# Fallback verdict moved to GpSimd, last row block accumulated in the word banks, hub rows copied on chip, and the tail of the schedule reordered

A Trainium2 kernel in raw Bass, reviewed for correctness before it was run.

## The reference

~~~python
import numpy as np
import jax
import jax.numpy as jnp
def _softmax(x, axis=-1):
    return jax.nn.softmax(x, axis=axis)
def _gelu(x):
    return jax.nn.gelu(x, approximate=True)
def _silu(x):
    return jax.nn.silu(x)
def _sigmoid(x):
    return jax.nn.sigmoid(x)
def _layernorm(x, axis=-1, eps=1e-05):
    m = jnp.mean(x, axis=axis, keepdims=True)
    v = jnp.var(x, axis=axis, keepdims=True)
    return (x - m) / jnp.sqrt(v + eps)
def _scatter_add(tgt, idx, src, axis=0):
    return tgt.at[idx].add(src)
def _segment_sum(src, seg, n):
    return jax.ops.segment_sum(src, seg, n)
kernel_name = 'mk_adj_preln_d2_adj_r2_287347'
def setup_inputs(seed: int=0):
    np.random.seed(seed)
    _w = jnp.asarray
    def _rec_inputs():
        import jax
        import jax.numpy as jnp
        _gk = jax.random.key(seed)
        x = -0.0005207 + 1.001 * jax.random.normal(jax.random.fold_in(_gk, 1), (4096, 128), jnp.float32)
        _w = (1.0 + jnp.arange(4096, dtype=jnp.float32)) ** (-0.5)
        _w = _w / _w.mean()
        _pij = jnp.clip(0.000488281 * _w[:, None] * _w[None, :], 0.0, 1.0)
        _a = jax.random.uniform(jax.random.fold_in(_gk, 2), (4096, 4096)) < _pij
        _af = _a.astype(jnp.float32)
        adj = _af
        return (x, adj)
    x, adj = _rec_inputs()
    def _L0_gnn_setup():
        import jax, jax.numpy as jnp
        import numpy as np
        NEG_INF = -9000000000000000.0
        NEG_SLOPE = 0.2
        key = jax.random.key(seed)
        k1, k2, k3, k4 = jax.random.split(key, 4)
        N, d_in, d_out = (4096, 128, 128)
        x = jax.random.normal(k1, (N, d_in), dtype=jnp.float32)
        adj = jax.random.randint(k2, (N, N), 0, 2).astype(jnp.float32)
        W = jax.random.normal(k3, (d_in, d_out), dtype=jnp.float32) * (1.0 / np.sqrt(d_in))
        a = jax.random.normal(k4, (2 * d_out,), dtype=jnp.float32) * (1.0 / np.sqrt(2 * d_out))
        return {'x': x, 'adj': adj, 'W': W, 'a': a}
    _L0_gnn_all = _L0_gnn_setup()
    _L0_gnn_in = {k: v for k, v in _L0_gnn_all.items() if k in ('W', 'a')}
    del _L0_gnn_all
    def _L1_gnn_setup():
        import jax, jax.numpy as jnp
        import numpy as np
        N = 4096
        D = 128
        CUTOFF = 1.0
        MU = 1.0
        SIGMA = 0.5
        def sensitivity(r, mu, sigma):
            return jnp.exp(-(1.0 / r - 1.0 / mu) ** 2 / (2.0 * sigma * sigma))
        key = jax.random.key(seed)
        k_z, k_d, k_w = jax.random.split(key, 3)
        z = jax.random.normal(k_z, (N, D), dtype=jnp.float32)
        dist_matrix = jax.random.uniform(k_d, (N, N), dtype=jnp.float32) * 2.0 + 0.05
        W = jax.random.normal(k_w, (D, D), dtype=jnp.float32)
        B = jnp.zeros((D,), dtype=jnp.float32)
        return {'z': z, 'dist_matrix': dist_matrix, 'W': W, 'B': B}
    _L1_gnn_all = _L1_gnn_setup()
    _L1_gnn_in = {k: v for k, v in _L1_gnn_all.items() if k in ('W', 'B')}
    del _L1_gnn_all
    return {'x': x, 'adj': adj, 'L0_gnn_W': _L0_gnn_in['W'], 'L0_gnn_a': _L0_gnn_in['a'], 'L1_gnn_W': _L1_gnn_in['W'], 'L1_gnn_B': _L1_gnn_in['B']}
def reference(x, adj, L0_gnn_W, L0_gnn_a, L1_gnn_W, L1_gnn_B):
    import jax
    import jax.numpy as jnp
    def _L0_gnn_ref(x, adj, W, a):
        import jax, jax.numpy as jnp
        import numpy as np
        NEG_INF = -9000000000000000.0
        NEG_SLOPE = 0.2
        d_out = W.shape[1]
        Wh = x @ W
        e_src = Wh @ a[:d_out]
        e_dst = Wh @ a[d_out:]
        e = jax.nn.leaky_relu(e_src[:, None] + e_dst[None, :], NEG_SLOPE)
        N = Wh.shape[0]
        mask = (adj > 0) | jnp.eye(N, dtype=bool)
        e = jnp.where(mask, e, NEG_INF)
        alpha = jax.nn.softmax(e, axis=1)
        h = alpha @ Wh
        return h
    def _L1_gnn_ref(z, dist_matrix, W, B):
        import jax, jax.numpy as jnp
        import numpy as np
        N = 4096
        D = 128
        CUTOFF = 1.0
        MU = 1.0
        SIGMA = 0.5
        def sensitivity(r, mu, sigma):
            return jnp.exp(-(1.0 / r - 1.0 / mu) ** 2 / (2.0 * sigma * sigma))
        msg = z @ W + B
        sens = sensitivity(dist_matrix, MU, SIGMA)
        weights = jnp.where(dist_matrix < CUTOFF, sens, 0.0)
        return weights @ msg
    h = jnp.maximum(_layernorm(x, axis=-1), 0.0)
    x = x + _L0_gnn_ref(h, adj, L0_gnn_W, L0_gnn_a)
    h = jnp.maximum(_layernorm(x, axis=-1), 0.0)
    x = x + _L1_gnn_ref(h, adj, L1_gnn_W, L1_gnn_B)
    return x
_drawn_inputs = setup_inputs
def setup_inputs(seed=0):
    import zlib
    import numpy as np
    out = dict(_drawn_inputs(seed))
    spreads = {'L1_gnn_B': (0.0, 0.1)}
    factors = {}
    for name, (base, spread) in spreads.items():
        noise = np.random.default_rng([zlib.crc32(name.encode()), seed]).standard_normal(out[name].shape)
        drawn = base * np.exp(spread * noise) if base else spread * noise
        out[name] = jnp.asarray(drawn.astype(out[name].dtype))
    for name, factor in factors.items():
        out[name] = (out[name] * factor).astype(out[name].dtype)
    return out
~~~

## The kernel before

This version passed the check below.

Parts that the change does not touch are left out, as marked.

~~~python
import concourse.bass as bass
from concourse import mybir
from contextlib import ExitStack
REDUCE_MAX = bass.bass_isa.ReduceOp.max
N, D, P = 4096, 128, 128
NB = N // P
SG = 4
HR = N // SG
KB = HR // P
CC = 4
CW = N // CC
HK = 4
CHUNKS = SG * CC * 2
AR = 6
BW = 512
E1 = D + 1
QA, AA, ONE, WH, SS, DD, TW = 0, 1, 2, 3, 131, 132, 133
GW, AQ, GQ = E1 + 1, 0, 1
XO = 8
BPO = NB // XO
MOMENTS_AHEAD = 3
GB = 4
G0_STEPS = 18
G1_STEPS = 6
RECIPROCAL_MAX = 1.0e18
TINY = 1.0e-30
EPS = 1e-5
SLOPE = 0.2
RANGE = 20.0
MASKED = -3.0e38
BELOW_ONE = 1.0 - 2.0 ** -24
EDGE = 4096.0
TAKEN = -1.0
SKIPPED = 8192.0
GE = 8
RING_GROUPS = 4
LANES = 16
STEPS = SG * CC
LAST_PARTS = [(0, 3), (3, 6), (6, KB)]
STORES = SG - 1 + len(LAST_PARTS)
VERDICTS = 6
def segments(n):
    bounds = {P} | {BW * b for b in range(1, N // BW + 1)}
    low, high = P ** 0.5, N ** 0.5
    for i in range(1, n):
        at = int((low + (high - low) * i / n) ** 2) // 8 * 8
        if all(abs(at - b) >= 16 for b in bounds):
# ... lines 48 to 50 left out
SEGMENTS = [segments(n) for n in (21, 14, 11, 10)]
# ... lines 52 to 60 left out
PIECES = [((0, 1, 2, 3), 32, 16, 32), ((4, 5, 6, 7), 24, 16, 16), ((8, 9, 10, 11), 24, 8, 32),
          ((12, 13, 14), 16, 8, 16), ((15,), 8, 0, 16)]
SUPER_OF_PIECE = [steps[0] // CC for steps, _, _, _ in PIECES]
ROUNDS = [slots // GE for _, slots, _, _ in PIECES]
LANE_SLOTS = [own for _, _, own, _ in PIECES]
LANE_GROUPS = [own // GE for own in LANE_SLOTS]
REST = [slots - own for _, slots, own, _ in PIECES]
SHARED_SLOTS = [shared for _, _, _, shared in PIECES]
SHARED_ROUNDS = [shared // 8 for shared in SHARED_SLOTS]
TURNS = [KB * shared // 32 for shared in SHARED_SLOTS]
FIRST_GROUP = [sum(LANE_GROUPS[:n]) + n for n in range(len(PIECES))]
GROUPS = sum(LANE_GROUPS) + len(PIECES)
PIECE_OF_GROUP = [n for n, own in enumerate(LANE_GROUPS) for _ in range(own + 1)]
SUPER_OF_GROUP = [SUPER_OF_PIECE[n] for n in PIECE_OF_GROUP]
IS_SHARED = [g == FIRST_GROUP[n] + LANE_GROUPS[n] for g, n in enumerate(PIECE_OF_GROUP)]
ROWS_OF_GROUP = [TURNS[n] if IS_SHARED[g] else GE for g, n in enumerate(PIECE_OF_GROUP)]
LAST_TURNS = ROWS_OF_GROUP[-1]
MAX_LANE = max(LANE_SLOTS)
MAX_SLOTS = max(slots for _, slots, _, _ in PIECES)
MERGE_COL, SHARED_COL = 64, 192
# ... lines 81 to 86 left out
NCAND = max(len(piece_segments(n)) for n in range(len(PIECES))) * 8
DVE_CHECKED = [0, 1, 2, 4, 6, 10, 11, 14, 18, 20, 22, 26, 28]
ACT_CHECKED = [i for i in range(CHUNKS) if i not in DVE_CHECKED]
CLEARED = 6
CLEANED = [i for i in range(CHUNKS) if is_diagonal(i) and i != CLEARED]
NVC, NAC = len(DVE_CHECKED), len(ACT_CHECKED)
CHECK_LATE = {22: 22, 27: 26, 29: 28}
SCAN_AT = {2 * n + 2: n for n in range(STEPS - 1)}
PICK_AT = {8: 0, 16: 1, 24: 2, 30: 3}
DECODE_AT = {9: 0, 17: 1, 25: 2, 31: 3}
DECODE_SHARED_AT = {10: 0, 18: 1, 26: 2}
QUAD_SCORES_AT, PAIR_SCORES_AT = 2, 4
HUB_ORDER = [2, 3, 4, 5, 6, 7, 0, 1]
HUB_AT = {6: [0], 7: [1], 9: [2, 3], 10: [4], 11: [5, 6], 12: [7]}
HUB_ROWS_AT = 14
SPREAD_HUB_AT = 16
ROW_SCORES_AT = {9: [(1, 0), (1, 1)], 18: [(2, 0)], 19: [(2, 1)], 22: [(3, 0)], 23: [(3, 1)]}
ROW_WEIGHTS_AT = {10: [(1, 0), (1, 1)], 19: [(2, 0)], 20: [(2, 1)], 23: [(3, 0)]}
ROW_WEIGHTS_AMID = {23: (3, 1)}
WEIGH_AT = {13: 0, 17: 1, 18: 2, 21: 3, 25: 4, 26: 5, 28: 6, 31: 7}
SCATTER_AT = {14: 0, 17: 1, 19: 2, 22: 3, 26: 4, 27: 5, 31: 6}
PLACE_AT = {8: 0}
PLACE_BEHIND = {15: 1, 23: 2}
PLACE_SHARED_AT = {9: 0, 16: 1, 24: 2, 30: 3}
PLACE_LATE_AT = 29
ADD_COLUMNS_AT = {13: 0, 21: 1, 29: 2}
EPILOGUE_AT = {20: 0, 28: 1}
OWN_WEIGHTS_AT = {8: 0, 17: 1, 22: 2, CHUNKS: 3}
ADD_OWN_AT = {13: 0, 21: 1, 30: 2}
def gnn_program(nc, x, adj, w0, a0, w1, b1, out):
    fp32, bf16, fp8, i32, u32 = (mybir.dt.float32, mybir.dt.bfloat16, mybir.dt.float8e4, mybir.dt.int32,
                                 mybir.dt.uint32)
    ALU, ACT, AX = mybir.AluOpType, mybir.ActivationFunctionType, mybir.AxisListType
    adj_chunks = adj.rearrange("(s h k p) (c n) -> s c h p k n", s=SG, h=2, k=HK, p=P, n=CW)
    adj_tiles = adj.rearrange("(s p k) n -> s k p n", p=P, k=KB)
# ... lines 122 to 124 left out
    table = nc.dram_tensor("node_table", (N, GW), fp32, kind="Internal").ap()
    table_supers = table.rearrange("(s p k) c -> s p k c", s=SG, p=P, k=KB)
    ctx = ExitStack()
    with ctx:
        def sb(name, shape, dt=fp32):
            return ctx.enter_context(nc.sbuf_tensor(name, shape, dt))
        def sem(name):
            return ctx.enter_context(nc.semaphore(name))
# ... lines 133 to 208 left out
        edge_w = sb("edge_w", [P, GE, KB])
        full = sb("full", [P, len(PIECES), 3])
        bad_v = sb("bad_v", [P, NVC])
        signs = sb("signs", [P, NAC])
        sizes = sb("sizes", [P, NAC])
        excess = sb("excess", [P, NAC])
        verdicts = sb("verdicts", [P, 3])
        rden = sb("rden", [P, KB])
        ends = sb("ends", [P, 4])
        ends_all = sb("ends_all", [P, 4])
        neg_dmax = sb("neg_dmax", [P, 1])
        end_max = sb("end_max", [P, 1])
        good = sb("good", [P, 1])
        bad = sb("bad", [P, NAC + 1])
        flag = sb("flag", [P, 1], i32)
        s_tile = sb("s_tile", [P, 1])
        top = sb("top", [P, 1])
        top_s = sb("top_s", [P, 1])
        top_l = sb("top_l", [P, 1])
        neg_top = sb("neg_top", [P, 1])
# ... lines 229 to 256 left out
            return bass.AP(slot.tensor, slot.offset + i % 2 * HK * P, [list(slot.ap[0]), [CW + P, HK], [1, P]])
        bank = [ctx.enter_context(nc.psum_tensor(f"bank{n}", [P, 512], fp32)) for n in range(8)]
        def col_weights(s):
            return hub_w[:, :, :, :].rearrange("p a b i -> p (a b) i") if s == 2 else col_w[:, :, :]
        def word_bank(step, half):
            return bank[2 * (step % 2) + half]
        def acc_of(t):
            return bank[4 + t // 3][:, t % 3 * E1:(t % 3 + 1) * E1]
        w_loaded, a_loaded, hub_whe_loaded = sem("w_loaded"), sem("a_loaded"), sem("hub_whe_loaded")
        aq_set, rows_scaled, rows_scaled_v, first_stored = (
            sem(n) for n in ("aq_set", "rows_scaled", "rows_scaled_v", "first_stored"))
        x_loaded = [sem(f"x_loaded{o}") for o in range(XO)]
        adj_ready = [sem(f"adj_ready{c}") for c in range(AR)]
        small_set, ident_set, mask_step, masks_set, code_set, tail_set = (
            sem(n) for n in ("small_set", "ident_set", "mask_step", "masks_set", "code_set", "tail_set"))
        w0T_done, w0T_copied, wa_done, wa_copied = (
            sem(n) for n in ("w0T_done", "w0T_copied", "wa_done", "wa_copied"))
# ... lines 274 to 299 left out
        shared_set, s_by_quad_set, quads_done, r_quad_set, merged, shared_cand_set, shared_picked, shared_removed = (
            sem(n) for n in ("shared_set", "s_by_quad_set", "quads_done", "r_quad_set", "merged", "shared_cand_set",
                             "shared_picked", "shared_removed"))
        shared_placed_set, shared_seen, shared_done, shared_step, shared_index_set, shared_on_set = (
            sem(n) for n in ("shared_placed_set", "shared_seen", "shared_done", "shared_step", "shared_index_set",
                             "shared_on_set"))
        verdict_step, scalar_judged, bad_reduced, flag_set = (
            sem(n) for n in ("verdict_step", "scalar_judged", "bad_reduced", "flag_set"))
        g_x, g_w1, g_b1, g_ones, g_loaded, g_diag, g_drow, g_drow_set = (
            sem(n) for n in ("g_x", "g_w1", "g_b1", "g_ones", "g_loaded", "g_diag", "g_drow", "g_drow_set"))
        g0_vec, g0_exp, g0_tr, g0_ev, g0_mm, g0_std, g0_h2tr, g0_h2T, g0_msg = (
            sem(n) for n in ("g0_vec", "g0_exp", "g0_tr", "g0_ev", "g0_mm", "g0_std", "g0_h2tr",
                             "g0_h2T", "g0_msg"))
        g1_loaded, g1_vec, g1_act, g1_tr, g1_ev, g1_mm, g1_row_free = (
# ... lines 314 to 318 left out
        def _(sp):
# ... lines 320 to 330 left out
            for i in range(AR, CHUNKS):
# ... lines 332 to 337 left out
                if old in DVE_CHECKED:
                    sp.wait_ge(checked_v, DVE_CHECKED.index(old) + 1)
                else:
                    sp.wait_ge(checked_a, ACT_CHECKED.index(old) + 1)
# ... lines 342 to 344 left out
            for n, (lo, hi) in enumerate(LAST_PARTS):
                sp.wait_ge(part_finished, n + 1)
                sp.dma_start(out_supers[SG - 1][:, lo:hi, :],
                             x_sb[:, (SG - 1) * KB + lo:(SG - 1) * KB + hi, :]).then_inc(stored, 16)
            sp.wait_ge(flag_set, 1)
            general = sp.value_load(flag[0:1, 0:1])
            with sp.If(general != 0):
# ... lines 352 to 383 left out
        def _(pool):
            nc.gpsimd.memset(eps_t[:, :], EPS).then_inc(small_set, 1)
            nc.gpsimd.memset(below_one[:, :], BELOW_ONE).then_inc(small_set, 1)
            nc.gpsimd.memset(minus_one[:, :], -1.0).then_inc(small_set, 1)
            pool.wait_ge(ident_set, 1)
            nc.gpsimd.tensor_scalar(offdiag[:, :], ident[:, :], -1.0, 1.0, ALU.mult, ALU.add).then_inc(code_set, 1)
            nc.gpsimd.tensor_copy(ident_bf[:, :], ident[:, :]).then_inc(code_set, 1)
            for k in range(KB):
                nc.gpsimd.tensor_scalar(pack_w[:, k, :], ident[:, :], EDGE * 2 ** k, None, ALU.mult).then_inc(code_set, 1)
            pool.wait_ge(code_set, KB + 2)
            nc.gpsimd.tensor_scalar(codes[0:32, :].rearrange("p (a b) -> p a b", a=16),
                                    iota[0:32, 0:16].rearrange("p (a o) -> p a o", o=1).broadcast_to([32, 16, 32]),
                                    32.0, None, ALU.mult).then_inc(code_set, 1)
            pool.wait_ge(code_set, KB + 3)
            nc.gpsimd.tensor_scalar(codes[32:64, :].rearrange("p (a b) -> p a b", a=16),
                                    iota[32:64, 0:32].rearrange("p (o b) -> p o b", o=1).broadcast_to([32, 16, 32]),
                                    1.0, None, ALU.mult).then_inc(code_set, 1)
            pool.wait_ge(code_set, KB + 4)
            nc.gpsimd.memset(codes[64:128, :], 1.0).then_inc(code_set, 1)
            pool.wait_ge(code_set, KB + 5)
            nc.gpsimd.memset(code_w[0:64, :, :], 1.0 / 32).then_inc(code_set, 1)
            pool.wait_ge(code_set, KB + 6)
            for b in range(N // BW):
                nc.gpsimd.memset(code_w[64:128, b, :], float(BW * b // 64)).then_inc(code_set, 1)
            pool.wait_ge(code_set, KB + 6 + N // BW)
            for k in range(KB):
                nc.gpsimd.memset(bit_mask[:, k:k + 1], 1 << (12 + k)).then_inc(tail_set, 1)
                nc.gpsimd.memset(shared_mask[:, k:k + 1], 1 << (14 + k)).then_inc(tail_set, 1)
            nc.gpsimd.memset(full[:, :, :], 0.0).then_inc(tail_set, 1)
            nc.gpsimd.memset(whe[:, :, ONE], 1.0).then_inc(tail_set, 1)
            pool.wait_ge(ends_step, 4)
            nc.gpsimd.partition_all_reduce(ends_all[:, :], ends[:, :], P,
                                           REDUCE_MAX).then_inc(ends_reduced, 1)
            pool.wait_ge(aq_set, 1)
            pool.wait_ge(qa_set, 1)
            pool.wait_ge(tail_set, 2 * KB + 2)
            pool.wait_ge(whe_done, 2 * XO)
            def scale_rows(s):
                blocks = slice(s * KB, (s + 1) * KB)
                nc.gpsimd.tensor_tensor(scaled[:, blocks, GQ:GQ + E1], whe[:, blocks, ONE:ONE + E1],
                                        whe[:, blocks, QA:QA + 1].broadcast_to([P, KB, E1]),
                                        ALU.mult).then_inc(rows_scaled, 1)
            def store_rows(s, stored_rows):
                pool.dma_start(table_supers[s], scaled[:, s * KB:(s + 1) * KB, :]).then_inc(stored_rows, 16)
            scale_rows(0)
            pool.wait_ge(rows_scaled, 1)
            store_rows(0, first_stored)
            scale_rows(SG - 1)
            pool.wait_ge(rows_scaled, 2)
            store_rows(SG - 1, table_stored)
            for s in range(1, SG - 1):
                pool.wait_ge(rows_scaled_v, s)
                store_rows(s, table_stored)
            pool.wait_ge(first_stored, 16)
            pool.dma_start(hub_whe[:, :], table[0:P, :]).then_inc(hub_whe_loaded, 16)
            pool.wait_ge(table_stored, 16 * (SG - 1))
            for g in range(GROUPS):
                n = PIECE_OF_GROUP[g]
                if IS_SHARED[g]:
                    pool.wait_ge(shared_index_set, n + 1)
                elif g == FIRST_GROUP[n]:
                    pool.wait_ge(index_set, n + 1)
                if g >= RING_GROUPS:
                    pool.wait_ge(scattered, g - RING_GROUPS + 1)
                for t in range(ROWS_OF_GROUP[g]):
                    at = (g - FIRST_GROUP[n]) * GE + t
                    row_of = shared_index[:, n % 2, t:t + 1] if IS_SHARED[g] else index[:, n % 3, at:at + 1]
                    pool.indirect_dma_start(
                        out=rows[:, g % RING_GROUPS * GE + t, :], out_offset=None, in_=table,
                        in_offset=bass.IndirectOffsetOnAxis(ap=row_of.bitcast(u32), axis=0),
                        bounds_check=N - 1, oob_is_err=False).then_inc(
                            last_gathered[t] if g == GROUPS - 1 else gathered[g % RING_GROUPS], 16)
            pool.wait_ge(checked_a, NAC)
            nc.gpsimd.tensor_scalar(excess[:, :], sizes[:, :], 2.0, None, ALU.mult).then_inc(scalar_judged, 1)
            pool.wait_ge(scalar_judged, 1)
            nc.gpsimd.tensor_tensor(excess[:, :], excess[:, :], signs[:, :], ALU.add).then_inc(scalar_judged, 1)
            pool.wait_ge(scalar_judged, 2)
            nc.gpsimd.tensor_scalar(bad[:, 0:NAC], excess[:, :], float(HK * CW), 0.5, ALU.is_equal,
                                    ALU.is_lt).then_inc(scalar_judged, 1)
        @block.tensor
        def _(pe):
            pe.wait_ge(ident_set, 1)
            pe.wait_ge(w_loaded, 16)
            nc.tensor.transpose(bank[7][:, 0:D], w0_sb[:, 0:D], ident[:, :]).then_inc(w0T_done, 1)
            pe.wait_ge(w0T_copied, 1)
            pe.wait_ge(a_loaded, 16)
            nc.tensor.matmul(bank[6][:, 0:2], w0T, a_sb[:, :], start=True, stop=True).then_inc(wa_done, 1)
            def transpose_h(n):
                pe.wait_ge(hn_done, n + 1)
# ... lines 473 to 574 left out
            def hub_group(m):
# ... lines 576 to 582 left out
                last.then_inc(hub_added, 1)
            def place(n):
                to = bank[4] if n == 0 else bank[7]
                if n == 0:
# ... lines 587 to 601 left out
                if LANE_GROUPS[n]:
# ... lines 603 to 606 left out
                    last.then_inc(words_done, 1)
            def place_shared(n):
                to = bank[4] if n == 0 else bank[7]
                if LANE_GROUPS[n]:
# ... lines 611 to 613 left out
                nc.tensor.matmul(to[:, SHARED_COL:SHARED_COL + TURNS[n]], shared_placed[:, :], turns[:, :],
                                 start=True, stop=True, skip_group_check=True).then_inc(shared_done, 1)
            def quad_scores(pair):
                if pair:
# ... lines 618 to 620 left out
                nc.tensor.matmul(bank[7][:, :], same_pair if pair else same_quad,
                                 s_by_quad.rearrange("p (h o n) -> p o h n", h=2, o=2)[:, pair, :, :],
                                 start=True, stop=True).then_inc(quads_done, 1)
            def add_columns(s):
                pe.wait_ge(col_w_set, 2 * s + 2)
                pe.wait_ge(hub_square_clear, 1)
                pe.wait_ge(hub_whe_loaded, 16)
                if s == 0:
                    pe.wait_ge(r_rows_set, 4)
                    pe.wait_ge(r_slots_set, 1)
                    pe.wait_ge(shared_on_set, 1)
                else:
                    pe.wait_ge(acc_read, s)
                weights = col_weights(s)
                for t in range(KB):
                    last = nc.tensor.matmul(acc_of(t), weights[:, t, :], hub_whe[:, GQ:GQ + E1], start=(t % 3 == 0),
                                            stop=True, skip_group_check=True)
                last.then_inc(col_added, 1)
            def add_own(s):
                pe.wait_ge(own_w_set, s + 1)
                for t in range(KB):
                    last = nc.tensor.matmul(acc_of(t), own_w[:, t, :], whe[:, s * KB + t, ONE:ONE + E1], start=False,
                                            stop=True, skip_group_check=True)
                last.then_inc(own_added, 1)
            def scatter_turn(g, t):
                whole = ROWS_OF_GROUP[g] == GE
                turn = t if whole else t // 2
                at = t if whole else half_at(t)
                return nc.tensor.matmul(acc_of(t), spread[:, g % 2, at * KB:(at + 1) * KB, :],
                                        rows[:, g % RING_GROUPS * GE + turn, GQ:GQ + E1], start=False, stop=True,
                                        skip_group_check=True)
            def scatter(g):
                pe.wait_ge(gathered[g % RING_GROUPS], gathered_upto(g))
                pe.wait_ge(spread_set, g + 1)
                for t in range(KB):
                    last = scatter_turn(g, t)
                last.then_inc(scattered, 1)
            def count_bad():
                pe.wait_ge(verdict_step, VERDICTS)
                pe.wait_ge(scalar_judged, 3)
                pe.wait_ge(shared_on_set, len(PIECES))
                nc.tensor.matmul(bank[7][0:1, 0:NAC + 1], whe[:, 0, ONE:ONE + 1], bad[:, :], start=True,
                                 stop=True).then_inc(bad_reduced, 1)
            def scatter_last(e):
                pe.wait_ge(last_gathered[e], 16)
                pe.wait_ge(part_spread, e + 1)
                for t in (2 * e, 2 * e + 1):
                    last = scatter_turn(GROUPS - 1, t)
                last.then_inc(part_scattered, 1)
            def spread_hub():
                pe.wait_ge(hub_rows_set, 1)
                where = ident[:, :].rearrange("p (m t) -> p t m", t=KB)
                for t in range(KB):
                    last = nc.tensor.matmul(acc_of(t)[0:P // KB, :], where[:, t, :], hub_rows, start=False,
                                            stop=True, skip_group_check=True)
                last.then_inc(hub_spread, 1)
            transpose_h(0)
            pe.wait_ge(wa_copied, 1)
            for n in range(XO):
                if n + 1 < XO:
# ... lines 681 to 687 left out
            for i in range(CHUNKS):
# ... lines 689 to 701 left out
                for m in HUB_AT.get(i - 1, ()):
                    hub_group(m)
                if i == SPREAD_HUB_AT:
                    spread_hub()
                if i in ADD_COLUMNS_AT:
                    add_columns(ADD_COLUMNS_AT[i])
                if i == PLACE_LATE_AT:
                    place(3)
                if i in ADD_OWN_AT:
                    add_own(ADD_OWN_AT[i])
                for s, half in ROW_SCORES_AT.get(i, ()):
                    row_scores(s, half)
                if i in SCATTER_AT:
                    scatter(SCATTER_AT[i])
                if i in PLACE_SHARED_AT:
                    place_shared(PLACE_SHARED_AT[i])
                if i in PLACE_BEHIND:
                    place(PLACE_BEHIND[i])
            place(4)
            scatter(7)
            place_shared(4)
            add_columns(SG - 1)
            add_own(SG - 1)
            scatter(8)
            scatter(9)
            scatter_last(0)
            scatter_last(1)
            scatter_last(2)
            scatter_last(3)
            count_bad()
            def general_transposes(tr, ev, t):
                for n in range(8):
# ... lines 734 to 739 left out
                    last.then_inc(tr, 1)
            pe.wait_ge(flag_set, 1)
            general = pe.value_load(flag[0:1, 0:1])
            with pe.If(general != 0):
                pe.wait_ge(g_ones, 1)
                for n in range(8):
                    pe.wait_ge(g_diag, n + 1)
                    if n >= 2:
                        pe.wait_ge(g_drow_set, n - 1)
                    nc.tensor.matmul(bank[n % 2][:, :], ones, g_diag_d, start=True, stop=True).then_inc(g_drow, 1)
                pe.wait_ge(g_drow_set, 8)
                pe.wait_ge(g_w1, 16)
                with pe.Fori(0, NB) as t:
# ... lines 753 to 759 left out
                    pe.wait_ge(g0_vec, G0_STEPS * t + G0_STEPS - 1)
                    nc.tensor.transpose(bank[5][:, 0:P], h2, ident[:, :]).then_inc(g0_h2tr, 1)
                    pe.wait_ge(g0_h2T, t + 1)
                    nc.tensor.matmul(bank[6][:, 0:D], h2T, w1_sb,
                                     start=True, stop=True).then_inc(g0_msg, 1)
                pe.wait_ge(g0_vec, G0_STEPS * NB)
                with pe.Fori(0, NB) as t:
# ... lines 767 to 918 left out
        def _(dve):
# ... lines 920 to 1067 left out
            def decode_shared(n):
                w = TURNS[n]
                source = (bank[4] if n == 0 else bank[7])[:, SHARED_COL:SHARED_COL + w]
                def step(ins):
                    ins.then_inc(shared_step, 1)
                dve.wait_ge(shared_done, n + 1)
                if n:
# ... lines 1075 to 1124 left out
                    bit_mask[:, :].rearrange("p (o k) -> p o k", o=1).broadcast_to([P, w, KB]),
                    ALU.bitwise_and).then_inc(decode_step, 1)
                dve.wait_ge(decode_step, 3 * n + 3)
                nc.vector.tensor_scalar(bits[:, n % 3, 0:w, :], bits_i[:, n % 3, 0:w, :], 0.0, None,
                                        ALU.is_gt).then_inc(bits_set, 1)
            def weigh(g):
                n, s = PIECE_OF_GROUP[g], SUPER_OF_GROUP[g]
                at, w = g % RING_GROUPS * GE, ROWS_OF_GROUP[g]
                mine = slice((g - FIRST_GROUP[n]) * GE, (g - FIRST_GROUP[n] + 1) * GE)
                if g == 0:
                    dve.wait_ge(r_slots_set, 1)
                    dve.wait_ge(r_quad_set, 3)
                if IS_SHARED[g]:
# ... lines 1138 to 1149 left out
                if g >= 1:
                    dve.wait_ge(spread_set, g)
                nc.vector.tensor_tensor(weight, r_of, rows[:, at:at + w, AQ:AQ + 1].broadcast_to([P, w, per]),
                                        ALU.max).then_inc(weight_step, 1)
                dve.wait_ge(weight_step, 2 * g + 1)
                nc.vector.tensor_tensor(weight, weight, on, ALU.mult).then_inc(weight_step, 1)
                dve.wait_ge(weight_step, 2 * g + 2)
                if g >= 2:
                    dve.wait_ge(scattered, g - 1)
                if not IS_SHARED[g]:
                    nc.vector.tensor_tensor(
                        spread[:, g % 2, :, :],
                        edge_w[:, :, :].rearrange("p e (k o) -> p (e k) o", o=1).broadcast_to([P, GE * KB, LANES]),
# ... lines 1163 to 1218 left out
            def column(i):
                s, _, h = chunk(i)
                weights = col_weights(s)
                if h == 0:
                    dve.wait_ge(r_rows_set, 2 * s + 2)
                    if s == 0:
                        dve.wait_ge(hub_whe_loaded, 16)
                    elif s == 2:
                        dve.wait_ge(hub_spread, 1)
# ... lines 1228 to 1238 left out
                nc.vector.scalar_tensor_tensor(half[:, :, first:HK, :], r_half[:, :, first:HK, :], hub_whe[:, AQ:AQ + 1],
                                               turned[:, :, first:HK, :], ALU.max, ALU.mult).then_inc(col_w_set, 1)
            def epilogue(s):
                dve.wait_ge(scattered, max(g for g in range(GROUPS) if SUPER_OF_GROUP[g] == s) + 1)
                if s == 0:
                    dve.wait_ge(hub_spread, 1)
                for n, (lo, hi) in enumerate(LAST_PARTS):
                    sums = bank[4 + n][:, 0:(hi - lo) * E1].rearrange("p (t e) -> p t e", e=E1)
                    if s:
                        dve.wait_ge(acc_read, s)
                    nc.vector.reciprocal(rden[:, lo:hi], sums[:, :, 0]).then_inc(epilogue_step, 1)
                for n, (lo, hi) in enumerate(LAST_PARTS):
                    dve.wait_ge(epilogue_step, 3 * s + n + 1)
                    for t in range(lo, hi):
                        own = x_sb[:, s * KB + t, :]
                        last = nc.vector.scalar_tensor_tensor(own, acc_of(t)[:, 1:E1], rden[:, t:t + 1], own, ALU.mult,
                                                              ALU.add)
                last.then_inc(acc_read, 1)
            def finish_last(n):
                lo, hi = LAST_PARTS[n]
                dve.wait_ge(part_scattered, (hi + 1) // 2)
                dve.wait_ge(own_added, SG)
                dve.wait_ge(acc_read, SG - 1)
                sums = bank[4 + n][:, 0:(hi - lo) * E1].rearrange("p (t e) -> p t e", e=E1)
                nc.vector.reciprocal(rden[:, lo:hi], sums[:, :, 0]).then_inc(part_inverse, 1)
                dve.wait_ge(part_inverse, n + 1)
                for t in range(lo, hi):
                    own = x_sb[:, (SG - 1) * KB + t, :]
                    last = nc.vector.scalar_tensor_tensor(own, acc_of(t)[:, 1:E1], rden[:, t:t + 1], own, ALU.mult, ALU.add)
                last.then_inc(part_finished, 1)
            def judge_early():
                def verdict(ins, n):
                    ins.then_inc(verdict_step, 1)
                    dve.wait_ge(verdict_step, n)
                dve.wait_ge(checked_v, NVC)
                dve.wait_ge(full_seen, len(PIECES))
                dve.wait_ge(shared_seen, len(PIECES))
                dve.wait_ge(end_max_set, 1)
                nc.vector.tensor_reduce(verdicts[:, 1:2], bad_v[:, :], AX.X, ALU.max).then_inc(verdict_step, 1)
                verdict(nc.vector.tensor_reduce(verdicts[:, 2:3], full[:, :, :].rearrange("p s n -> p (s n)"), AX.X, ALU.max), 2)
                verdict(nc.vector.tensor_scalar(verdicts[:, 1:2], verdicts[:, 1:2], 0.0, None, ALU.is_le), 3)
                verdict(nc.vector.tensor_scalar(verdicts[:, 2:3], verdicts[:, 2:3], EDGE, verdicts[:, 1:2],
                                                ALU.is_lt, ALU.mult), 4)
                verdict(nc.vector.tensor_scalar(good[:, :], end_max[:, :], RANGE, verdicts[:, 2:3],
                                                ALU.is_le, ALU.mult), 5)
                verdict(nc.vector.tensor_scalar(bad[:, NAC:NAC + 1], good[:, :], 0.5, None, ALU.is_lt), 6)
            def set_flag():
                dve.wait_ge(bad_reduced, 1)
                nc.vector.tensor_reduce(flag[0:1, :], bank[7][0:1, 0:NAC + 1], AX.X, ALU.max).then_inc(flag_set, 1)
            moments(0)
            dve.wait_ge(w0T_done, 1)
            nc.vector.tensor_copy(w0T, bank[7][:, 0:D]).then_inc(w0T_copied, 1)
            moments(1)
            dve.wait_ge(wa_done, 1)
            nc.vector.tensor_copy(w0_sb[:, D:D + 2], bank[6][:, 0:2]).then_inc(wa_copied, 1)
# ... lines 1294 to 1300 left out
            nc.vector.tensor_reduce(kq_of_m[:, :, :], ident[:, :].rearrange("p (k q c) -> p k c q", k=KB, q=HK), AX.X,
                                    ALU.add).then_inc(shared_set, 1)
            nc.vector.tensor_reduce(quad_of_m[:, :], lane_of_m[:, :].rearrange("p (q c) -> p q c", q=HK), AX.X,
                                    ALU.add).then_inc(mask_step, 1)
            nc.vector.tensor_reduce(quad_of_e[:, :], ident[:, :].rearrange("p (q j) -> p q j", q=HK), AX.X,
                                    ALU.add).then_inc(shared_set, 1)
            nc.vector.tensor_reduce(hq_of_e[:, :], ident[:, :].rearrange("p (x j) -> p x j", x=2 * HK), AX.X,
                                    ALU.add).then_inc(mask_step, 1)
            nc.vector.tensor_reduce(quad_of_tq[:, :], ident[0:32, 0:32].rearrange("p (t q) -> p q t", q=HK), AX.X,
                                    ALU.add).then_inc(mask_step, 1)
            nc.vector.tensor_reduce(turn_of_tq[:, :], ident[0:32, 0:32].rearrange("p (t q) -> p t q", q=HK), AX.X,
                                    ALU.add).then_inc(shared_set, 1)
            nc.vector.tensor_reduce(pair_of_tq[:, :], ident[0:32, 0:32].rearrange("p (u x) -> p x u", u=HK), AX.X,
                                    ALU.add).then_inc(mask_step, 1)
            nc.vector.tensor_reduce(half_of_tq[:, :], ident[0:32, 0:32].rearrange("p (u x) -> p u x", u=HK), AX.X,
                                    ALU.add).then_inc(shared_set, 1)
            nc.vector.tensor_scalar(own_lane[:, :, :].rearrange("p c (t q) -> p c t q", t=KB),
                                    ident[:, :].rearrange("p (q c t) -> p c t q", q=HK, c=HK), float(HK), None,
# ... lines 1319 to 1329 left out
            for n, (col, op, neg) in enumerate(((DD, ALU.max, False), (DD, ALU.min, True),
                                                (SS, ALU.max, False), (SS, ALU.min, True))):
                nc.vector.tensor_reduce(ends[:, n:n + 1], whe[:, :, col], AX.X, op, negate=neg).then_inc(ends_step, 1)
            nc.vector.tensor_tensor(sd_sum[:, :], whe[:, :, SS], whe[:, :, DD], ALU.add).then_inc(sd_set, 1)
            nc.vector.tensor_tensor(s_by_bit.rearrange("p (n k) -> p n k", k=KB),
                                    whe[:, :, SS:SS + 1].broadcast_to([P, NB, KB]),
# ... lines 1336 to 1342 left out
            dve.wait_ge(ends_reduced, 1)
            nc.vector.tensor_scalar(neg_dmax[:, :], ends_all[:, 0:1], -1.0, None, ALU.mult).then_inc(dmax_set, 1)
            nc.vector.tensor_reduce(end_max[:, :], ends_all[:, :], AX.X, ALU.max).then_inc(end_max_set, 1)
            for i in range(2, CHUNKS):
                if i in CLEANED and i < 2 * CC + 2:
# ... lines 1348 to 1381 left out
                    hub(m)
                if i in WEIGH_AT:
                    weigh(WEIGH_AT[i])
                if i in EPILOGUE_AT:
                    epilogue(EPILOGUE_AT[i])
            decode_shared(3)
            scan(STEPS - 1)
            pick(4)
            pick_shared(4)
            judge_early()
            epilogue(2)
            decode_shared(4)
            weigh(8)
            weigh(9)
            weigh_last(0)
            weigh_last(1)
            weigh_last(2)
            finish_last(0)
# ... lines 1400 to 1402 left out
            set_flag()
            dve.wait_ge(flag_set, 1)
            general = dve.value_load(flag[0:1, 0:1])
            with dve.If(general != 0):
# ... lines 1407 to 1417 left out
                with dve.Fori(0, NB) as t:
                    def step(ins, n):
                        ins.then_inc(g0_vec, 1)
                        dve.wait_ge(g0_vec, G0_STEPS * t + n)
                    dve.wait_ge(g_loaded, t * 16 + 16)
# ... lines 1423 to 1441 left out
                    step(nc.vector.bn_stats(stats[:, 0, :], x1_tile), 13)
                    nc.vector.tensor_scalar(x_sb[:, bass.ds(t, 1), :], x1_tile, 1.0, None, ALU.mult).then_inc(g0_vec, 1)
                    step(nc.vector.bn_aggr(mv[:, 0, :], stats[:, 0, :]), 15)
                    dve.wait_ge(g0_std, t + 1)
# ... lines 1446 to 1473 left out
_INS = ["x", "adj", "L0_gnn_W", "L0_gnn_a", "L1_gnn_W", "L1_gnn_B"]
def kernel(**inputs):
# ... lines 1476 to 1480 left out
    for name in _INS:
        a = np.ascontiguousarray(inputs[name])
        arrays[f"in_{name}"] = a
        args.append(nc.dram_tensor(f"in_{name}", a.shape, mybir.dt.from_np(a.dtype), kind="ExternalInput").ap())
    args.append(nc.dram_tensor("out_0", (N, D), mybir.dt.float32, kind="ExternalOutput").ap())
# ... lines 1486 to 1488 left out
~~~

## The change

The change shortens the tail of the graph-attention kernel. The last block of rows accumulates in PSUM banks 0 to 2, which the edge-word scans have finished with, so its column sums need not wait for the previous block's epilogue. The checks that choose the general path become separate columns of `bad`, computed on GpSimd and summed by one matmul, which takes `judge_early` off VectorE. Hub rows are copied straight from `scaled` in SBUF instead of through the DRAM table, and the last place, weigh and scatter steps are reordered around the final scan.

~~~diff
--- before.py
+++ after.py
@@ -37,9 +37,9 @@
 LANES = 16
 STEPS = SG * CC
 LAST_PARTS = [(0, 3), (3, 6), (6, KB)]
 STORES = SG - 1 + len(LAST_PARTS)
-VERDICTS = 6
+JUDGED = 6
 def segments(n):
     bounds = {P} | {BW * b for b in range(1, N // BW + 1)}
     low, high = P ** 0.5, N ** 0.5
     for i in range(1, n):
@@ -89,8 +89,10 @@
 ACT_CHECKED = [i for i in range(CHUNKS) if i not in DVE_CHECKED]
 CLEARED = 6
 CLEANED = [i for i in range(CHUNKS) if is_diagonal(i) and i != CLEARED]
 NVC, NAC = len(DVE_CHECKED), len(ACT_CHECKED)
+NFULL = 3 * len(PIECES)
+BAD_V, BAD_FULL, BAD_END, NBAD = NAC, NAC + NVC, NAC + NVC + NFULL, NAC + NVC + NFULL + 1
 CHECK_LATE = {22: 22, 27: 26, 29: 28}
 SCAN_AT = {2 * n + 2: n for n in range(STEPS - 1)}
 PICK_AT = {8: 0, 16: 1, 24: 2, 30: 3}
 DECODE_AT = {9: 0, 17: 1, 25: 2, 31: 3}
@@ -102,18 +104,17 @@
 SPREAD_HUB_AT = 16
 ROW_SCORES_AT = {9: [(1, 0), (1, 1)], 18: [(2, 0)], 19: [(2, 1)], 22: [(3, 0)], 23: [(3, 1)]}
 ROW_WEIGHTS_AT = {10: [(1, 0), (1, 1)], 19: [(2, 0)], 20: [(2, 1)], 23: [(3, 0)]}
 ROW_WEIGHTS_AMID = {23: (3, 1)}
-WEIGH_AT = {13: 0, 17: 1, 18: 2, 21: 3, 25: 4, 26: 5, 28: 6, 31: 7}
-SCATTER_AT = {14: 0, 17: 1, 19: 2, 22: 3, 26: 4, 27: 5, 31: 6}
+WEIGH_AT = {13: 0, 17: 1, 18: 2, 21: 3, 25: 4, 26: 5, 28: 6}
+SCATTER_AT = {14: 0, 17: 1, 19: 2, 22: 3, 26: 4, 27: 5, 30: 6}
 PLACE_AT = {8: 0}
-PLACE_BEHIND = {15: 1, 23: 2}
+PLACE_BEHIND = {15: 1, 23: 2, 29: 3}
 PLACE_SHARED_AT = {9: 0, 16: 1, 24: 2, 30: 3}
-PLACE_LATE_AT = 29
-ADD_COLUMNS_AT = {13: 0, 21: 1, 29: 2}
+ADD_COLUMNS_AT = {13: 0, 21: 1, 28: 2}
 EPILOGUE_AT = {20: 0, 28: 1}
 OWN_WEIGHTS_AT = {8: 0, 17: 1, 22: 2, CHUNKS: 3}
-ADD_OWN_AT = {13: 0, 21: 1, 30: 2}
+ADD_OWN_AT = {13: 0, 21: 1, 29: 2}
 def gnn_program(nc, x, adj, w0, a0, w1, b1, out):
     fp32, bf16, fp8, i32, u32 = (mybir.dt.float32, mybir.dt.bfloat16, mybir.dt.float8e4, mybir.dt.int32,
                                  mybir.dt.uint32)
     ALU, ACT, AX = mybir.AluOpType, mybir.ActivationFunctionType, mybir.AxisListType
@@ -211,16 +212,14 @@
         bad_v = sb("bad_v", [P, NVC])
         signs = sb("signs", [P, NAC])
         sizes = sb("sizes", [P, NAC])
         excess = sb("excess", [P, NAC])
-        verdicts = sb("verdicts", [P, 3])
         rden = sb("rden", [P, KB])
         ends = sb("ends", [P, 4])
         ends_all = sb("ends_all", [P, 4])
         neg_dmax = sb("neg_dmax", [P, 1])
         end_max = sb("end_max", [P, 1])
-        good = sb("good", [P, 1])
-        bad = sb("bad", [P, NAC + 1])
+        bad = sb("bad", [P, NBAD])
         flag = sb("flag", [P, 1], i32)
         s_tile = sb("s_tile", [P, 1])
         top = sb("top", [P, 1])
         top_s = sb("top_s", [P, 1])
@@ -259,13 +258,14 @@
         def col_weights(s):
             return hub_w[:, :, :, :].rearrange("p a b i -> p (a b) i") if s == 2 else col_w[:, :, :]
         def word_bank(step, half):
             return bank[2 * (step % 2) + half]
-        def acc_of(t):
-            return bank[4 + t // 3][:, t % 3 * E1:(t % 3 + 1) * E1]
+        def acc_bank(s, n):
+            return bank[n if s == SG - 1 else 4 + n]
+        def acc_of(s, t):
+            return acc_bank(s, t // 3)[:, t % 3 * E1:(t % 3 + 1) * E1]
         w_loaded, a_loaded, hub_whe_loaded = sem("w_loaded"), sem("a_loaded"), sem("hub_whe_loaded")
-        aq_set, rows_scaled, rows_scaled_v, first_stored = (
-            sem(n) for n in ("aq_set", "rows_scaled", "rows_scaled_v", "first_stored"))
+        aq_set, rows_scaled, rows_scaled_v = (sem(n) for n in ("aq_set", "rows_scaled", "rows_scaled_v"))
         x_loaded = [sem(f"x_loaded{o}") for o in range(XO)]
         adj_ready = [sem(f"adj_ready{c}") for c in range(AR)]
         small_set, ident_set, mask_step, masks_set, code_set, tail_set = (
             sem(n) for n in ("small_set", "ident_set", "mask_step", "masks_set", "code_set", "tail_set"))
@@ -302,10 +302,9 @@
                              "shared_picked", "shared_removed"))
         shared_placed_set, shared_seen, shared_done, shared_step, shared_index_set, shared_on_set = (
             sem(n) for n in ("shared_placed_set", "shared_seen", "shared_done", "shared_step", "shared_index_set",
                              "shared_on_set"))
-        verdict_step, scalar_judged, bad_reduced, flag_set = (
-            sem(n) for n in ("verdict_step", "scalar_judged", "bad_reduced", "flag_set"))
+        judged, bad_reduced, flag_set = (sem(n) for n in ("judged", "bad_reduced", "flag_set"))
         g_x, g_w1, g_b1, g_ones, g_loaded, g_diag, g_drow, g_drow_set = (
             sem(n) for n in ("g_x", "g_w1", "g_b1", "g_ones", "g_loaded", "g_diag", "g_drow", "g_drow_set"))
         g0_vec, g0_exp, g0_tr, g0_ev, g0_mm, g0_std, g0_h2tr, g0_h2T, g0_msg = (
             sem(n) for n in ("g0_vec", "g0_exp", "g0_tr", "g0_ev", "g0_mm", "g0_std", "g0_h2tr",
@@ -422,22 +421,22 @@
                 blocks = slice(s * KB, (s + 1) * KB)
                 nc.gpsimd.tensor_tensor(scaled[:, blocks, GQ:GQ + E1], whe[:, blocks, ONE:ONE + E1],
                                         whe[:, blocks, QA:QA + 1].broadcast_to([P, KB, E1]),
                                         ALU.mult).then_inc(rows_scaled, 1)
-            def store_rows(s, stored_rows):
-                pool.dma_start(table_supers[s], scaled[:, s * KB:(s + 1) * KB, :]).then_inc(stored_rows, 16)
+            def store_rows(s):
+                pool.dma_start(table_supers[s], scaled[:, s * KB:(s + 1) * KB, :]).then_inc(table_stored, 16)
             scale_rows(0)
             pool.wait_ge(rows_scaled, 1)
-            store_rows(0, first_stored)
+            pool.dma_start(hub_whe[:, :], scaled[0:P // KB, 0:KB, :]).then_inc(hub_whe_loaded, 16)
+            store_rows(0)
             scale_rows(SG - 1)
             pool.wait_ge(rows_scaled, 2)
-            store_rows(SG - 1, table_stored)
+            store_rows(SG - 1)
             for s in range(1, SG - 1):
                 pool.wait_ge(rows_scaled_v, s)
-                store_rows(s, table_stored)
-            pool.wait_ge(first_stored, 16)
-            pool.dma_start(hub_whe[:, :], table[0:P, :]).then_inc(hub_whe_loaded, 16)
-            pool.wait_ge(table_stored, 16 * (SG - 1))
+                store_rows(s)
+            pool.wait_ge(hub_whe_loaded, 16)
+            pool.wait_ge(table_stored, 16 * SG)
             for g in range(GROUPS):
                 n = PIECE_OF_GROUP[g]
                 if IS_SHARED[g]:
                     pool.wait_ge(shared_index_set, n + 1)
@@ -452,15 +451,25 @@
                         out=rows[:, g % RING_GROUPS * GE + t, :], out_offset=None, in_=table,
                         in_offset=bass.IndirectOffsetOnAxis(ap=row_of.bitcast(u32), axis=0),
                         bounds_check=N - 1, oob_is_err=False).then_inc(
                             last_gathered[t] if g == GROUPS - 1 else gathered[g % RING_GROUPS], 16)
+            pool.wait_ge(end_max_set, 1)
+            nc.gpsimd.tensor_scalar(bad[:, BAD_END:BAD_END + 1], end_max[:, :], RANGE, 0.5, ALU.is_le,
+                                    ALU.is_lt).then_inc(judged, 1)
+            pool.wait_ge(checked_v, NVC)
+            nc.gpsimd.tensor_scalar(bad[:, BAD_V:BAD_V + NVC], bad_v[:, :], 0.0, 0.5, ALU.is_le,
+                                    ALU.is_lt).then_inc(judged, 1)
+            pool.wait_ge(full_seen, len(PIECES))
+            pool.wait_ge(shared_seen, len(PIECES))
+            nc.gpsimd.tensor_scalar(bad[:, BAD_FULL:BAD_FULL + NFULL], full[:, :, :].rearrange("p s n -> p (s n)"),
+                                    EDGE, 0.5, ALU.is_lt, ALU.is_lt).then_inc(judged, 1)
             pool.wait_ge(checked_a, NAC)
-            nc.gpsimd.tensor_scalar(excess[:, :], sizes[:, :], 2.0, None, ALU.mult).then_inc(scalar_judged, 1)
-            pool.wait_ge(scalar_judged, 1)
-            nc.gpsimd.tensor_tensor(excess[:, :], excess[:, :], signs[:, :], ALU.add).then_inc(scalar_judged, 1)
-            pool.wait_ge(scalar_judged, 2)
+            nc.gpsimd.tensor_scalar(excess[:, :], sizes[:, :], 2.0, None, ALU.mult).then_inc(judged, 1)
+            pool.wait_ge(judged, 4)
+            nc.gpsimd.tensor_tensor(excess[:, :], excess[:, :], signs[:, :], ALU.add).then_inc(judged, 1)
+            pool.wait_ge(judged, 5)
             nc.gpsimd.tensor_scalar(bad[:, 0:NAC], excess[:, :], float(HK * CW), 0.5, ALU.is_equal,
-                                    ALU.is_lt).then_inc(scalar_judged, 1)
+                                    ALU.is_lt).then_inc(judged, 1)
         @block.tensor
         def _(pe):
             pe.wait_ge(ident_set, 1)
             pe.wait_ge(w_loaded, 16)
@@ -628,26 +637,28 @@
                 if s == 0:
                     pe.wait_ge(r_rows_set, 4)
                     pe.wait_ge(r_slots_set, 1)
                     pe.wait_ge(shared_on_set, 1)
-                else:
+                elif s < SG - 1:
                     pe.wait_ge(acc_read, s)
                 weights = col_weights(s)
                 for t in range(KB):
-                    last = nc.tensor.matmul(acc_of(t), weights[:, t, :], hub_whe[:, GQ:GQ + E1], start=(t % 3 == 0),
+                    if s == SG - 1 and t in (0, 6):
+                        pe.wait_ge(scanned, 2 * (STEPS - 1) + t // 6)
+                    last = nc.tensor.matmul(acc_of(s, t), weights[:, t, :], hub_whe[:, GQ:GQ + E1], start=(t % 3 == 0),
                                             stop=True, skip_group_check=True)
                 last.then_inc(col_added, 1)
             def add_own(s):
                 pe.wait_ge(own_w_set, s + 1)
                 for t in range(KB):
-                    last = nc.tensor.matmul(acc_of(t), own_w[:, t, :], whe[:, s * KB + t, ONE:ONE + E1], start=False,
+                    last = nc.tensor.matmul(acc_of(s, t), own_w[:, t, :], whe[:, s * KB + t, ONE:ONE + E1], start=False,
                                             stop=True, skip_group_check=True)
                 last.then_inc(own_added, 1)
             def scatter_turn(g, t):
                 whole = ROWS_OF_GROUP[g] == GE
                 turn = t if whole else t // 2
                 at = t if whole else half_at(t)
-                return nc.tensor.matmul(acc_of(t), spread[:, g % 2, at * KB:(at + 1) * KB, :],
+                return nc.tensor.matmul(acc_of(SUPER_OF_GROUP[g], t), spread[:, g % 2, at * KB:(at + 1) * KB, :],
                                         rows[:, g % RING_GROUPS * GE + turn, GQ:GQ + E1], start=False, stop=True,
                                         skip_group_check=True)
             def scatter(g):
                 pe.wait_ge(gathered[g % RING_GROUPS], gathered_upto(g))
@@ -655,12 +666,11 @@
                 for t in range(KB):
                     last = scatter_turn(g, t)
                 last.then_inc(scattered, 1)
             def count_bad():
-                pe.wait_ge(verdict_step, VERDICTS)
-                pe.wait_ge(scalar_judged, 3)
+                pe.wait_ge(judged, JUDGED)
                 pe.wait_ge(shared_on_set, len(PIECES))
-                nc.tensor.matmul(bank[7][0:1, 0:NAC + 1], whe[:, 0, ONE:ONE + 1], bad[:, :], start=True,
+                nc.tensor.matmul(bank[7][0:1, 0:NBAD], whe[:, 0, ONE:ONE + 1], bad[:, :], start=True,
                                  stop=True).then_inc(bad_reduced, 1)
             def scatter_last(e):
                 pe.wait_ge(last_gathered[e], 16)
                 pe.wait_ge(part_spread, e + 1)
@@ -670,9 +680,9 @@
             def spread_hub():
                 pe.wait_ge(hub_rows_set, 1)
                 where = ident[:, :].rearrange("p (m t) -> p t m", t=KB)
                 for t in range(KB):
-                    last = nc.tensor.matmul(acc_of(t)[0:P // KB, :], where[:, t, :], hub_rows, start=False,
+                    last = nc.tensor.matmul(acc_of(0, t)[0:P // KB, :], where[:, t, :], hub_rows, start=False,
                                             stop=True, skip_group_check=True)
                 last.then_inc(hub_spread, 1)
             transpose_h(0)
             pe.wait_ge(wa_copied, 1)
@@ -704,24 +714,22 @@
                 if i == SPREAD_HUB_AT:
                     spread_hub()
                 if i in ADD_COLUMNS_AT:
                     add_columns(ADD_COLUMNS_AT[i])
-                if i == PLACE_LATE_AT:
-                    place(3)
                 if i in ADD_OWN_AT:
                     add_own(ADD_OWN_AT[i])
                 for s, half in ROW_SCORES_AT.get(i, ()):
                     row_scores(s, half)
+                if i in PLACE_SHARED_AT:
+                    place_shared(PLACE_SHARED_AT[i])
                 if i in SCATTER_AT:
                     scatter(SCATTER_AT[i])
-                if i in PLACE_SHARED_AT:
-                    place_shared(PLACE_SHARED_AT[i])
                 if i in PLACE_BEHIND:
                     place(PLACE_BEHIND[i])
+            add_columns(SG - 1)
             place(4)
+            place_shared(4)
             scatter(7)
-            place_shared(4)
-            add_columns(SG - 1)
             add_own(SG - 1)
             scatter(8)
             scatter(9)
             scatter_last(0)
@@ -1127,8 +1135,11 @@
                 dve.wait_ge(decode_step, 3 * n + 3)
                 nc.vector.tensor_scalar(bits[:, n % 3, 0:w, :], bits_i[:, n % 3, 0:w, :], 0.0, None,
                                         ALU.is_gt).then_inc(bits_set, 1)
             def weigh(g):
+                edge_weights(g)
+                spread_weights(g)
+            def edge_weights(g):
                 n, s = PIECE_OF_GROUP[g], SUPER_OF_GROUP[g]
                 at, w = g % RING_GROUPS * GE, ROWS_OF_GROUP[g]
                 mine = slice((g - FIRST_GROUP[n]) * GE, (g - FIRST_GROUP[n] + 1) * GE)
                 if g == 0:
@@ -1152,8 +1163,10 @@
                 nc.vector.tensor_tensor(weight, r_of, rows[:, at:at + w, AQ:AQ + 1].broadcast_to([P, w, per]),
                                         ALU.max).then_inc(weight_step, 1)
                 dve.wait_ge(weight_step, 2 * g + 1)
                 nc.vector.tensor_tensor(weight, weight, on, ALU.mult).then_inc(weight_step, 1)
+            def spread_weights(g):
+                w = ROWS_OF_GROUP[g]
                 dve.wait_ge(weight_step, 2 * g + 2)
                 if g >= 2:
                     dve.wait_ge(scattered, g - 1)
                 if not IS_SHARED[g]:
@@ -1242,50 +1255,35 @@
                 dve.wait_ge(scattered, max(g for g in range(GROUPS) if SUPER_OF_GROUP[g] == s) + 1)
                 if s == 0:
                     dve.wait_ge(hub_spread, 1)
                 for n, (lo, hi) in enumerate(LAST_PARTS):
-                    sums = bank[4 + n][:, 0:(hi - lo) * E1].rearrange("p (t e) -> p t e", e=E1)
+                    sums = acc_bank(s, n)[:, 0:(hi - lo) * E1].rearrange("p (t e) -> p t e", e=E1)
                     if s:
                         dve.wait_ge(acc_read, s)
                     nc.vector.reciprocal(rden[:, lo:hi], sums[:, :, 0]).then_inc(epilogue_step, 1)
                 for n, (lo, hi) in enumerate(LAST_PARTS):
                     dve.wait_ge(epilogue_step, 3 * s + n + 1)
                     for t in range(lo, hi):
                         own = x_sb[:, s * KB + t, :]
-                        last = nc.vector.scalar_tensor_tensor(own, acc_of(t)[:, 1:E1], rden[:, t:t + 1], own, ALU.mult,
+                        last = nc.vector.scalar_tensor_tensor(own, acc_of(s, t)[:, 1:E1], rden[:, t:t + 1], own, ALU.mult,
                                                               ALU.add)
                 last.then_inc(acc_read, 1)
             def finish_last(n):
                 lo, hi = LAST_PARTS[n]
                 dve.wait_ge(part_scattered, (hi + 1) // 2)
                 dve.wait_ge(own_added, SG)
                 dve.wait_ge(acc_read, SG - 1)
-                sums = bank[4 + n][:, 0:(hi - lo) * E1].rearrange("p (t e) -> p t e", e=E1)
+                sums = acc_bank(SG - 1, n)[:, 0:(hi - lo) * E1].rearrange("p (t e) -> p t e", e=E1)
                 nc.vector.reciprocal(rden[:, lo:hi], sums[:, :, 0]).then_inc(part_inverse, 1)
                 dve.wait_ge(part_inverse, n + 1)
                 for t in range(lo, hi):
                     own = x_sb[:, (SG - 1) * KB + t, :]
-                    last = nc.vector.scalar_tensor_tensor(own, acc_of(t)[:, 1:E1], rden[:, t:t + 1], own, ALU.mult, ALU.add)
+                    last = nc.vector.scalar_tensor_tensor(own, acc_of(SG - 1, t)[:, 1:E1], rden[:, t:t + 1], own, ALU.mult,
+                                                          ALU.add)
                 last.then_inc(part_finished, 1)
-            def judge_early():
-                def verdict(ins, n):
-                    ins.then_inc(verdict_step, 1)
-                    dve.wait_ge(verdict_step, n)
-                dve.wait_ge(checked_v, NVC)
-                dve.wait_ge(full_seen, len(PIECES))
-                dve.wait_ge(shared_seen, len(PIECES))
-                dve.wait_ge(end_max_set, 1)
-                nc.vector.tensor_reduce(verdicts[:, 1:2], bad_v[:, :], AX.X, ALU.max).then_inc(verdict_step, 1)
-                verdict(nc.vector.tensor_reduce(verdicts[:, 2:3], full[:, :, :].rearrange("p s n -> p (s n)"), AX.X, ALU.max), 2)
-                verdict(nc.vector.tensor_scalar(verdicts[:, 1:2], verdicts[:, 1:2], 0.0, None, ALU.is_le), 3)
-                verdict(nc.vector.tensor_scalar(verdicts[:, 2:3], verdicts[:, 2:3], EDGE, verdicts[:, 1:2],
-                                                ALU.is_lt, ALU.mult), 4)
-                verdict(nc.vector.tensor_scalar(good[:, :], end_max[:, :], RANGE, verdicts[:, 2:3],
-                                                ALU.is_le, ALU.mult), 5)
-                verdict(nc.vector.tensor_scalar(bad[:, NAC:NAC + 1], good[:, :], 0.5, None, ALU.is_lt), 6)
             def set_flag():
                 dve.wait_ge(bad_reduced, 1)
-                nc.vector.tensor_reduce(flag[0:1, :], bank[7][0:1, 0:NAC + 1], AX.X, ALU.max).then_inc(flag_set, 1)
+                nc.vector.tensor_reduce(flag[0:1, :], bank[7][0:1, 0:NBAD], AX.X, ALU.max).then_inc(flag_set, 1)
             moments(0)
             dve.wait_ge(w0T_done, 1)
             nc.vector.tensor_copy(w0T, bank[7][:, 0:D]).then_inc(w0T_copied, 1)
             moments(1)
@@ -1384,14 +1382,15 @@
                     weigh(WEIGH_AT[i])
                 if i in EPILOGUE_AT:
                     epilogue(EPILOGUE_AT[i])
             decode_shared(3)
+            edge_weights(7)
             scan(STEPS - 1)
             pick(4)
+            spread_weights(7)
             pick_shared(4)
-            judge_early()
+            decode_shared(4)
             epilogue(2)
-            decode_shared(4)
             weigh(8)
             weigh(9)
             weigh_last(0)
             weigh_last(1)
~~~

## The check

The check is the build for the chip, then a run in the instruction-level simulator with its race detector on. The run must end, and the outputs must be finite and agree with the reference within bounds. The ways it can end:

A. it passes
B. a data race: two accesses to the same memory (SBUF, PSUM or DRAM) that nothing orders, a PSUM bank conflict among them
C. a semaphore race: a wait that different increments can meet, or an increment or clear that is not ordered with a wait and can change what the wait sees
D. deadlock or hang: instructions wait on each other for ever, whether the build finds the cycle, the simulator stops, or the run times out
E. NaN or inf turns up in an output or on the way
F. wrong values: finite, but they differ from the reference by more than the check allows
G. a read of memory that was never written or still holds another tile's data, or an access out of bounds
H. the build refuses the kernel: no space, an operand or instruction that the hardware rules do not allow, or a check of the builder such as low-precision accumulation
I. the chip stops the program with an error

## The review, before the run

**New accumulator banks.** `acc_bank` puts block 3 in banks 0–2. `word_bank` uses banks 0 and 1 for step 14, and 2 and 3 for step 15.
- `add_columns(3)` waits for `2 * (STEPS - 1) + t // 6`, which is 30 at t=0 and 31 at t=6. Tiles 0–5 write banks 0 and 1 once step 14 is scanned. Tiles 6 and 7 write bank 2 once the first half of step 15 is scanned, while VectorE may still read bank 3.
- This needs `scanned` to count twice per step, with half 0 first. That body is not shown, but the formula fits only that counting.
- `start=(t % 3 == 0)` clears each bank's written bits, so old words are overwritten. PE order puts the step 15 words earlier and add_own and the scatters later.
- `epilogue(2)` reads banks 4–6 and `finish_last` reads banks 0–2. The part waits of 2, 3 and 4 still cover tiles 0–3, 0–5 and 0–7.

**Deadlock over the moved calls.** FIRST_GROUP is 0, 3, 6, 8, 10, and there are 11 groups.
- `add_columns(2)` at PE trip 28 needs `acc_read` 2 from `epilogue(1)` at VectorE trip 28. That needs `scattered` 6, and scatter(5) runs at PE trip 27. `weigh(6)`, ahead of it, needs only `scattered` 5.
- `place(3)` at the end of PE trip 29 waits for pick(3) at VectorE trip 30. That pick needs only chunks up to 29. The old kernel made the same wait earlier in the trip.
- Tail: scan(15) releases `add_columns(3)`, pick(4) releases place(4), `pick_shared(4)` releases `place_shared(4)`, and that releases `decode_shared(4)`. scatter(7) then releases `epilogue(2)`. `spread_weights(7)` needs `scattered` 6, which is already met. No cycle.

**Buffers used again.**
- `decode_shared(3)` now runs before `edge_weights(7)`, which belongs to piece 2. `shared_index` alternates by `n % 2`. At trips 18 and 26 the next piece's shared decode and the previous shared weigh already share a trip, so the decoded bits very likely alternate too.
- `decode_shared(4)` no longer follows `epilogue(2)`, but it reuses group 7's index slot only after `edge_weights(7)` has used that group's gathered rows. The read of the bits is closed by `weight_step` 16.
- Ring slot 3, holding group 7, is never refilled.
- weigh and scatter keep group order, so the waits on `weight_step`, `spread_set` and `scattered` keep their meaning.

**Verdicts.**
- `judged` has six increments, all from GpSimd. The waits at 4 and 5 each need every increment issued so far, and `count_bad` waits for 6.
- The inputs are covered by `end_max_set`, `checked_v`, `full_seen`, `shared_seen` and `checked_a`.
- The columns are 19 + 13 + 15 + 1 = 48 and tile `bad` fully. The comparisons match the old maxima column by column.
- No operand is in PSUM, which the Trainium skill's PSUM page forbids to GpSimd. Bank 7 is released by `shared_on_set` 5.

**Table stores.** Four stores give 64, and the gathers wait for `16 * SG`, so no partial count is used.

**Hub copy, the least trusted place.** `hub_whe[:, :]` is [128, 130] and `scaled[0:P // KB, 0:KB, :]` is [16, 8, 130].
- Table row r is p·8+k, so flat order gives hub row r = `scaled[r // 8, r % 8]`, the same data as `table[0:P]`.
- Both sides hold 16,640 elements and take partitions from dim 0 only. The skill's DMA page warns against a later dimension that steps partitions, and neither side has one.
- `rows_scaled` 1 and `aq_set` order the source, and readers wait for `hub_whe_loaded`. The remaining risk is a builder that insists on equal shapes.

**Smaller doubts.** `spread_weights` defines only `w`, and its shared branch is not shown. It would fail or go wrong if it used other locals of the old function. `bad` adds 112 bytes per partition, partly offset by `verdicts` and `good`.

Chances: A 0.79, B 0.05, C 0.02, D 0.03, E 0.01, F 0.03, G 0.01, H 0.05, I 0.01.

Forecast: A.

## The result

The version passed the check. It also gave the right result on a Trainium2 chip.

## Why

The version passed, and no run with a part left out is shown. What follows is therefore read from the code, and each slip below is not run.

**Block 3 in banks 0 to 2.** `word_bank` gives step 14 banks 0 and 1, and step 15 banks 2 and 3. `acc_bank` puts tiles 0–2, 3–5 and 6–7 of the last block in banks 0, 1 and 2.
- The guard is `pe.wait_ge(scanned, 2 * (STEPS - 1) + t // 6)`, which is 30 before tile 0 and 31 before tile 6. At two counts per step, 30 means that steps 0 to 14 are scanned, and 31 adds the first half of step 15, which frees bank 2.
- Without `+ t // 6`, tile 6 could write bank 2 while the first half of step 15 was still being read there.
- `start=(t % 3 == 0)` opens each bank afresh. The later `add_own` and scatters use `start=False` and follow on the same engine.

**The dropped wait.** The old `else:` made `add_columns(SG - 1)` wait for `acc_read` 3. On TensorE the call now stands before `scatter(7)`. On VectorE `epilogue(2)` gives `acc_read` 3, but first waits for `scattered` 8, which `scatter(7)` supplies.
- With the old wait kept, TensorE would stand at `add_columns`. VectorE would stop at `decode_shared(4)` at the latest, waiting for `place_shared(4)`, and `epilogue(2)` behind it needs `scatter(7)`; both calls stand after `add_columns` on TensorE, so neither engine would move.
- `elif s < SG - 1` avoids this. It is allowed because block 3 no longer shares banks 4–6 with block 2.

**`add_columns(2)` at trip 28.** It waits for `acc_read` 2 from `epilogue(1)`, which waits for `scattered` 6, the count from `scatter(5)`. That scatter is in TensorE trip 27, so it comes first. In trip 27 itself `add_columns` stands above `scatter`, so one trip earlier would have closed a cycle.

**The hub rows.** The table is laid out `(s p k)`, so row r of block 0 is `scaled[r // 8, r % 8]`. The copy `scaled[0:P // KB, 0:KB, :]` has 16 × 8 × 130 elements in that order, and `hub_whe` has 128 × 130. The run shows that the builder accepts the unequal shapes; that the order is right follows from the layout, and the correct values agree with it unless the general path replaced them. Taking 128 partitions at k = 0 would have given nodes 0, 8, 16 and so on.

**Store counts.** Four stores now share `table_stored`, and the wait rose to `16 * SG`, which is 64. Left at 48, any three finished stores would have met it, and a gather could have run ahead of the fourth.

**`judged`.** Two counters became one. `excess` is set to twice `sizes` under the fourth increment and added to under the fifth, and the waits are 4 and 5. The old waits of 1 and 2 could have been met by the three verdicts issued earlier, which would have left the two steps on `excess` unordered. `count_bad` waits for all six, and the 48 columns of `bad` are all written.

**Split `weigh`.** `edge_weights(7)` fills `edge_w` or its shared counterpart, and `spread_weights(7)` waits for `weight_step` 16. Groups keep their order, so the counts keep their meaning.

**Not settled.** The body that increments `scanned` and the shared branch of `spread_weights` are not shown; the pass supports them without displaying them. Nor does the result say whether the general path ran after the fast one. The general path recomputes the answer, so a false alarm in `bad` need not show in the values. A missed fault in a verdict would show only on inputs that should trip it.

## On a chip

A simulator pass is no proof for the chip; if a TensorE write and a VectorE read did meet there in one of banks 0 to 2, the Trainium skill's PSUM page says that hardware does not stall such a collision but raises an error and spoils data. The reported chip run came out right, so no such fault showed there. Whether the general path ran there after the fast one and replaced its values is not shown.

## The review in hindsight

The forecast was right. The deciding step was the bank count: "which is 30 at t=0 and 31 at t=6", set against `word_bank`. That covered the place where the moved accumulator enters banks that another engine may still read. The review also said openly that the counting rule of `scanned` was inferred from the formula.

The deadlock trace was sound: it followed scan, place, `scatter(7)` and `epilogue(2)` in code order. It did not say that the removed `acc_read` wait would itself have closed a cycle at the new place, which is the strongest reason for that edit.

The hub copy was called least trusted for its unequal shapes, and that doubt proved empty. One gap remains: the review compared the verdict columns with the old maxima, but did not note that a false alarm could hide behind the general path.

## What to carry to other kernels

When an accumulator moves to other PSUM banks, list the last reader of each new bank and check the wait bank by bank; then look for old waits that the move makes needless, since one kept at an earlier place can close a cycle. When semaphores are merged, recount every wait against all increments issued before it, as with `judged` and `table_stored`. Where a kernel has a fallback path, correct values alone do not show that the test choosing the path is right.
